# A change to a kernel

A Trainium2 kernel in raw Bass. Each change is traced through the code before it is run; then its result is given, and at the end why.

## The inputs

From the reference program:

~~~python
kernel_name = 'mk_cond_resid_d2_seqx_r4_56b5e0'
_drawn_inputs = setup_inputs
def setup_inputs(seed: int=0):
    np.random.seed(seed)
    _w = jnp.asarray
    def _rec_inputs():
        import jax
        import jax.numpy as jnp
        _rk = jax.random.key(seed)
        x = -0.000125 + 0.9999 * jax.random.normal(jax.random.fold_in(_rk, 1), (128, 64, 512), jnp.float32)
        _lenS = 64 - jax.random.randint(jax.random.fold_in(_rk, 7), (128,), 0, max(1, 64 // 4) + 1, jnp.int32)
        _lenS2 = 64 - jax.random.randint(jax.random.fold_in(_rk, 8), (128,), 0, max(1, 64 // 4) + 1, jnp.int32)
        cond_2048 = 0.000782532 + 0.100527 * jax.random.normal(jax.random.fold_in(_rk, 11), (128, 512), jnp.float32)
        return (x, cond_2048)
    x, cond_2048 = _rec_inputs()
    def _L0_cond_setup():
        import jax, jax.numpy as jnp
        import numpy as np
        key = jax.random.key(seed)
        k1, k2, k3 = jax.random.split(key, 3)
        B, L, D, K = (4, 1024, 512, 4)
        x = jax.random.normal(k1, (B, L, D), dtype=jnp.float32)
        w = jax.random.normal(k2, (K, 1, D), dtype=jnp.float32) * 0.1
        b = jax.random.normal(k3, (D,), dtype=jnp.float32) * 0.1
        return {'x': x, 'w': w, 'b': b}
    _L0_cond_all = _L0_cond_setup()
    _L0_cond_in = {k: v for k, v in _L0_cond_all.items() if k in ('b',)}
    del _L0_cond_all
    def _L1_cond_setup():
        import jax, jax.numpy as jnp
        import numpy as np
        B, T, D = (16, 128, 512)
        key = jax.random.key(seed)
        k0, k1, k2, k3 = jax.random.split(key, 4)
        scale = 1.0 / np.sqrt(D)
        return {'initial_state': jax.random.normal(k0, (B, D), jnp.float32), 'inputs': jax.random.normal(k1, (B, T, D), jnp.float32), 'W_ih': jax.random.normal(k2, (D, 3 * D), jnp.float32) * scale, 'W_hh': jax.random.normal(k3, (D, 3 * D), jnp.float32) * scale, 'b_ih': jnp.zeros((3 * D,), jnp.float32), 'b_hh': jnp.zeros((3 * D,), jnp.float32)}
    _L1_cond_all = _L1_cond_setup()
    _L1_cond_in = {k: v for k, v in _L1_cond_all.items() if k in ('W_ih', 'W_hh', 'b_ih', 'b_hh')}
    del _L1_cond_all
    return {'x': x, 'cond_2048': cond_2048, 'L0_cond_b': _L0_cond_in['b'], 'L1_cond_W_ih': _L1_cond_in['W_ih'], 'L1_cond_W_hh': _L1_cond_in['W_hh'], 'L1_cond_b_ih': _L1_cond_in['b_ih'], 'L1_cond_b_hh': _L1_cond_in['b_hh']}
def setup_inputs(seed=0):
    import zlib
    import numpy as np
    out = dict(_drawn_inputs(seed))
    spreads = {'L1_cond_b_ih': (0.0, 0.1), 'L1_cond_b_hh': (0.0, 0.272)}
    factors = {}
    for name, (base, spread) in spreads.items():
        noise = np.random.default_rng([zlib.crc32(name.encode()), seed]).standard_normal(out[name].shape)
        drawn = base * np.exp(spread * noise) if base else spread * noise
        out[name] = jnp.asarray(drawn.astype(out[name].dtype))
    for name, factor in factors.items():
        out[name] = (out[name] * factor).astype(out[name].dtype)
    return out
~~~

## The kernel

This version passes the check below. Parts that the changes do not touch are left out, as marked.

~~~python
from contextlib import ExitStack
import concourse.bass as bass
from concourse import mybir
P = 128
F32 = mybir.dt.float32
F32R = mybir.dt.float32r
ALU = mybir.AluOpType
ACT = mybir.ActivationFunctionType
KW = 4
BANK = 512
RING = 4
EARLY = 16
POINTS = 10
BULK_FIRST, BULK_LAST = 1, 13
def conv_residual_gru(
    nc: bass.Bass,
    x: bass.AP,
    taps: bass.AP,
    conv_b: bass.AP,
    w_ih: bass.AP,
    w_hh: bass.AP,
    b_ih: bass.AP,
    b_hh: bass.AP,
    out: bass.AP,
):
    B, T, D = x.shape
    K = taps.shape[0]
    NG = w_ih.shape[1]
    assert B == P and 2 * T == P and NG == 3 * D and D == 4 * P == BANK and K == 2 * T and taps.shape[1] == D
    KB = D // P
    R, Z, N = 0, D, 2 * D
    C0 = P // EARLY
    G0 = D // C0
    NB0 = G0 * P // BANK
    QUARTERS = 4
    PAIRS = D // 2
    NBANK = PAIRS // 2
    BLOCK = 4
    NBLOCK = PAIRS // BLOCK
    HL_RING, T_RING = 3, 4
    UNIT = 32
    NUNIT = PAIRS // UNIT
    STAGE = 16
    LATE = T - EARLY
    QUAD = 32
    QUADS = P // QUAD
    def in_order(tile):
        return tile[:, :].rearrange("b (k q r) -> b q k r", k=KB, r=QUAD)
    def gate_in_order(tile):
        return tile[:, :].rearrange("b (q k r) -> b q k r", k=KB, r=QUAD)
    def place_of(ch):
        return ch // QUAD % KB * P + ch // P * QUAD + ch % QUAD
    xres = nc.dram_tensor("xres", [T, D, B], F32, kind="Internal").ap()
    tap_pad = nc.dram_tensor("tap_pad", [2 * EARLY, D], F32, kind="Internal").ap()
    kernel_parts = nc.dram_tensor("kernel_parts", [D, 2, P], F32, kind="Internal").ap()
    top = [2048]
    def place(name, cols, dtype=F32, parts=P):
        t = nc.alloc_sbuf_tensor_at(name, [parts, cols], dtype, offset=top[0])
        top[0] += cols * KW
        return t
    hi, lo, raw, w_at = [], [], [], {}
    for name in ("ih", "hh"):
        w_at[name] = top[0]
# ... lines 64 to 66 left out
        top[0] = lo_at
        raw.append(place(f"w_{name}_raw", KB * NG))
    x_at = top[0]
    x_unit = [place(f"x_unit{n}", B * UNIT) for n in range(2)]
    toep_at = top[0]
    toep_span = place("toep_span", G0 * P, F32R)
    toep_end = top[0]
    TOEP = 2 * BLOCK * P
    toep = [toep_span[:, n * TOEP:(n + 1) * TOEP] for n in range(T_RING)]
    top[0] = toep_at + T_RING * TOEP * KW
    parts = [place(f"x_parts{n}", BLOCK * 2 * B, F32R) for n in range(HL_RING)]
    tmp = [place(f"tmp{n}", 2 * B) for n in range(2)]
    stage = [place(f"stage{n}", STAGE * B) for n in range(2)]
# ... lines 80 to 85 left out
    xT = [xT0, xT1, xT2, xT3]
# ... lines 87 to 90 left out
    bias_early = place("bias_early", G0)
    ident = place("ident", P)
    bias_d = place("bias_d", KB)
    assert top[0] <= nc.SBUF_PARTITION_SIZE_BYTES - 64
    top[0] = x_at
    x_early = place("x_early", B * G0)
    assert top[0] <= toep_at
    top[0] = toep_end
    toep_early = toep_span[:, :].bitcast(F32)
    quarter = [None] * QUARTERS
    for n in reversed(range(QUARTERS)):
        quarter[n] = place(f"early_result{n}", G0 // QUARTERS * B)
    assert top[0] <= gru_end
    top[0] = w_at["hh"]
    k_full = place("k_full", KB * P)
    k_parts = place("k_parts", KB * 2 * P, F32R)
    x_row, h0 = place("x_row", D), place("h0", D)
    x_row_by_k = place("x_row_by_k", D)
    tap_rows = place("tap_rows", D, parts=EARLY)
    tap_zeros = place("tap_zeros", D, parts=EARLY)
    lag0_row = place("lag0_row", 8, parts=EARLY)
    bias_tmp = place("bias_tmp", N)
    assert top[0] <= w_at["hh"] + KB * NG * KW
    ctx = ExitStack()
    with ctx:
        bank = [ctx.enter_context(nc.psum_tensor(f"bank{n}", [P, BANK], F32)) for n in range(8)]
        ps_r, ps_z, ps_in, ps_hn, ps_hT = bank[:5]
        conv_bank = bank[5:]
        ps_x0 = bank[7]
        def sem(name):
            return ctx.enter_context(nc.semaphore(name))
        ident_set = sem("ident_set")
        toep_zeroed = sem("toep_zeroed")
        toep_cleared = sem("toep_cleared")
        tap_rows_loaded = sem("tap_rows_loaded")
        lag0_row_set = sem("lag0_row_set")
        tap_zeros_set = sem("tap_zeros_set")
        tap_rows_ready = sem("tap_rows_ready")
        tap_pad_stored = sem("tap_pad_stored")
        h0_by_k_ready = sem("h0_by_k_ready")
        x_row_by_k_ready = sem("x_row_by_k_ready")
        k_zeroed = sem("k_zeroed")
        h0_loaded = sem("h0_loaded")
        x_row_loaded = sem("x_row_loaded")
        x_row_done = sem("x_row_done")
        x_early_loaded = sem("x_early_loaded")
        toep_early_loaded = sem("toep_early_loaded")
        bias_loaded = sem("bias_loaded")
        conv_bias_loaded = sem("conv_bias_loaded")
        bias_rz_ready = sem("bias_rz_ready")
# ... lines 141 to 147 left out
        w_hi_ready = sem("w_hi_ready")
# ... lines 149 to 153 left out
        early_stored = [sem(f"early_stored{n}") for n in range(QUARTERS)]
# ... lines 155 to 162 left out
        xT_loaded = [sem(f"xT_loaded{n}") for n in range(RING)]
# ... lines 164 to 184 left out
        ROUNDS = T // RING
        PEELED = EARLY // RING
        assert BULK_LAST < EARLY and (BULK_LAST - BULK_FIRST + 1) * POINTS >= NBANK
        def rounds(eng, body):
            for i in range(PEELED):
                for u in range(RING):
                    body(i, u)
            with eng.Fori(PEELED, ROUNDS - 1) as i:
                for u in range(RING):
                    body(i, u)
            for u in range(RING):
                body(ROUNDS - 1, u)
        def last(i, u):
            return not isinstance(i, bass.RuntimeValue) and i == ROUNDS - 1 and u == RING - 1
        def bulk_bank(t, point):
            if isinstance(t, int) and BULK_FIRST <= t <= BULK_LAST:
                m = (t - BULK_FIRST) * POINTS + point
                return m if m < NBANK else None
            return None
        def split_block(t, point):
            m = bulk_bank(t, point)
            if m is None or m % 2 or m // 2 + 2 >= NBLOCK:
                return None
            return m // 2 + 2
        GATES = ((R, Z, N), (R, N, Z))
        W_PARTS = [(w, k, g) for w in range(2) for g in GATES[w] for k in range(KB)]
        def w_cols(k, g):
            return slice(k * NG + g, k * NG + g + D)
        def on_pool(w, k, g):
            return k == KB - 1
        def number(w, k, g):
            before = W_PARTS[:W_PARTS.index((w, k, g)) + 1]
            return sum(on_pool(*part) == on_pool(w, k, g) for part in before)
        def low_weights(eng, w, k, g):
            cols = w_cols(k, g)
            return eng.tensor_tensor(lo[w][:, cols], raw[w][:, cols], hi[w][:, cols].bitcast(F32), ALU.subtract)
        def x_block(j):
            c0 = j % (UNIT // BLOCK) * BLOCK
            unit = j // (UNIT // BLOCK) % 2
            return x_unit[unit][:, :].rearrange("p (b g) -> p g b", g=UNIT)[:, c0:c0 + BLOCK, :]
        def part_block(j, low):
            return parts[j % HL_RING][:, :].rearrange("p (g l b) -> p g l b", l=2, b=B)[:, :, low, :]
        block = ctx.enter_context(nc.Block())
        @block.sync
        def _(sp):
            sp.dma_start(h0[:, :], taps).then_inc(h0_loaded, 16)
            sp.dma_start(tap_rows[:, :], taps[K - EARLY:K, :]).then_inc(tap_rows_loaded, 16)
            sp.dma_start(x_row[:, :], x[:, 0, :]).then_inc(x_row_loaded, 16)
            for c in range(C0):
                sp.dma_start(
                    x_early[c * EARLY:(c + 1) * EARLY, :].rearrange("s (b g) -> s b g", g=G0),
                    x[:, 0:EARLY, c * G0:(c + 1) * G0].rearrange("b s g -> s b g"),
                ).then_inc(x_early_loaded, 16)
            sp.wait_ge(toep_zeroed, 2)
            sp.wait_ge(tap_pad_stored, 16 * 2)
            for c in range(C0):
                first = tap_pad[:, c * G0:(c + 1) * G0]
                sp.dma_start(
                    toep_early[c * EARLY:(c + 1) * EARLY, c * EARLY * G0:(c + 1) * EARLY * G0].rearrange(
                        "s (u g) -> s u g", g=G0),
                    bass.AP(first.tensor, first.offset, [[D, EARLY], [D, EARLY], [1, G0]]),
                ).then_inc(toep_early_loaded, 16)
            def load_weights(w, matrix):
                for g in GATES[w]:
                    for q4 in range(QUADS):
                        sp.dma_start(
                            raw[w][q4 * QUAD:(q4 + 1) * QUAD, :].rearrange("r (k n) -> r k n", k=KB)[:, :, g:g + D],
                            matrix[q4 * P:(q4 + 1) * P, g:g + D].rearrange("(k r) n -> r k n", r=QUAD),
                        ).then_inc(raw_loaded[w][g // D], 16)
            load_weights(0, w_ih)
            for tile, source in ((bias_rz, b_ih[0:N]), (bias_tmp, b_hh[0:N]),
                                 (bias_in, b_ih[N:NG]), (bias_hn, b_hh[N:NG])):
                sp.dma_start(tile[:, :], source.partition_broadcast(P)).then_inc(bias_loaded, 16)
            load_weights(1, w_hh)
            for n in range(QUARTERS):
                sp.wait_ge(early_evicted, (n + 1) * NB0 // QUARTERS)
                per = G0 // QUARTERS
                for c in range(C0):
                    e = place_of(c * G0 + n * per)
                    sp.dma_start(xres[LATE:T, e:e + per, :].rearrange("u g b -> u (g b)"),
                                 quarter[n][c * EARLY:(c + 1) * EARLY, :]).then_inc(early_stored[n], 16)
            def load_xT(u, back):
                sp.dma_start(
                    xT[u][:, :].rearrange("p (k b) -> p k b", b=B),
                    xres[bass.ds(back, 1), :, :].rearrange("o (k p) b -> p (o k) b", p=P),
                ).then_inc(xT_loaded[u], 16)
            def load_x_quarter(unit, b4):
                for c in range(2):
                    ch = unit * 2 * UNIT + c * UNIT
                    bs = slice(b4 * B // 4, (b4 + 1) * B // 4)
                    sp.dma_start(
                        x_unit[unit % 2][c * T:(c + 1) * T, :].rearrange("s (b g) -> s b g", g=UNIT)[:, bs],
                        x[bs, :, ch:ch + UNIT].rearrange("b s g -> s b g"),
                    ).then_inc(x_unit_loaded[unit % 2], 16)
            def load_toep(j):
                unit, g = j * BLOCK // UNIT, j * BLOCK % UNIT
                for c in range(2):
                    ch = unit * 2 * UNIT + c * UNIT + g
                    first = kernel_parts[ch:ch + BLOCK, :, 0:T]
                    source = bass.AP(first.tensor, first.offset, [[1, T], [P, 2 * BLOCK], [1, T]])
                    sp.dma_start(
                        toep[j % T_RING][c * T:(c + 1) * T].bitcast(F32).rearrange(
                            "s (n e) -> s n e", e=P)[:, :, c * T:(c + 1) * T],
                        source,
                    ).then_inc(toep_loaded[j % T_RING], 16)
            def store_stage(n):
                unit, g = n * STAGE // UNIT, n * STAGE % UNIT
                sp.wait_ge(stage_ready, (n + 1) * STAGE // 2)
                for c in range(2):
                    e = place_of(unit * 2 * UNIT + c * UNIT + g)
                    sp.dma_start(xres[0:LATE, e:e + STAGE, :].rearrange("u g b -> u (g b)"),
                                 stage[n % 2][c * T:c * T + LATE, :]).then_inc(stage_stored[n % 2], 16)
            for n in range(QUARTERS):
                sp.wait_ge(early_stored[n], 16 * C0)
            load_xT(1, T - 2)
            sp.wait_ge(early_done, NB0)
            sp.wait_ge(toep_cleared, 1)
            sp.wait_ge(k_parts_stored, 16 * QUADS)
            for b4 in range(4):
                load_x_quarter(0, b4)
            for j in range(T_RING):
                load_toep(j)
            load_xT(2, T - 3)
            load_xT(3, T - 4)
            for b4 in range(4):
                load_x_quarter(1, b4)
            def bulk(t, point):
                m = bulk_bank(t, point)
                if m is None:
                    return
                if m % 2 == 0 and m >= 2 and m // 2 + 3 < NBLOCK:
                    sp.wait_ge(conv_done, m)
                    load_toep(m // 2 + 3)
                if m % 8 == 2 and m > 2:
                    store_stage(m // 8 - 1)
                unit, b4 = (m + 21) // 16, (m + 21) % 16 // 2
                if m % 2 and 2 <= unit < NUNIT and b4 < 4:
                    if b4 == 0:
                        sp.wait_ge(x_lo_ready, (unit - 1) * UNIT // BLOCK)
                    load_x_quarter(unit, b4)
            def store_out(u, t):
                for q4 in range(QUADS):
                    sp.dma_start(
                        out[:, bass.ds(t, 1), :].rearrange("(Q s) o (q e) -> q s Q (o e)", s=QUAD, e=P)[q4],
                        outZ[u % 2][q4 * QUAD:(q4 + 1) * QUAD, :].rearrange("s (Q e) -> s Q e", e=P),
                    ).then_inc(out_stored[u % 2], 16)
            def step(i, u):
                t = i * RING + u
                for point in range(POINTS):
                    bulk(t, point)
                sp.wait_ge(outZ_ready, t + 1)
                store_out(u, t)
                if isinstance(t, int):
                    if t + RING < EARLY:
                        load_xT(u, T - 1 - RING - t)
                    if t == BULK_LAST:
                        store_stage(NBANK * 2 // STAGE - 1)
                        for n in range(2):
                            sp.wait_ge(stage_stored[n], 32 * (PAIRS // STAGE // 2))
                        for late in range(EARLY, t + RING + 1):
                            load_xT(late % RING, T - 1 - late)
# ... lines 346 to 350 left out
            for n in range(2):
                sp.wait_ge(out_stored[n], 16 * QUADS * T // 2)
        @block.gpsimd
        def _(pool):
            nc.gpsimd.memset(ident[:, :], 0.0).then_inc(ident_set, 1)
            pool.wait_ge(ident_set, 1)
            nc.gpsimd.affine_select(out=ident[:, :], in_=ident[:, :], compare_op=ALU.not_equal, fill=1.0, base=0,
                                    pattern=[[-1, P]], channel_multiplier=1).then_inc(ident_set, 1)
            nc.gpsimd.memset(lag0_row[:, :], 0.0).then_inc(lag0_row_set, 1)
            pool.wait_ge(lag0_row_set, 1)
            nc.gpsimd.affine_select(out=lag0_row[:, :], in_=lag0_row[:, :], compare_op=ALU.not_equal, fill=1.0,
                                    base=1 - EARLY, pattern=[[0, 8]], channel_multiplier=1).then_inc(lag0_row_set, 1)
            nc.gpsimd.memset(tap_zeros[:, :], 0.0).then_inc(tap_zeros_set, 1)
            nc.gpsimd.memset(toep_early[:, 5 * G0 * P // 8:], 0.0).then_inc(toep_zeroed, 1)
            nc.gpsimd.memset(k_parts[:, :].bitcast(F32).rearrange("p (k j) -> p k j", j=P)[:, :, T:P],
                             0.0).then_inc(k_zeroed, 1)
            pool.wait_ge(bias_loaded, 16 * 4)
            nc.gpsimd.tensor_tensor(bias_rz[:, :], bias_rz[:, :], bias_tmp[:, :], ALU.add).then_inc(bias_rz_ready, 1)
            for n, (w, k, g) in enumerate(W_PARTS):
                if on_pool(w, k, g):
                    pool.wait_ge(w_hi_ready, n + 1)
                    low_weights(nc.gpsimd, w, k, g).then_inc(w_lo_pool_ready, 1)
            pool.wait_ge(early_done, NB0)
            nc.gpsimd.memset(toep_early[:, 0:T_RING * TOEP], 0.0).then_inc(toep_cleared, 1)
        @block.scalar
        def _(act):
            for q4 in range(QUADS):
                act.dma_start(bias_d[q4 * QUAD:(q4 + 1) * QUAD, :],
                              conv_b[q4 * P:(q4 + 1) * P].rearrange("(k r) -> r k", r=QUAD),
                              allow_slow_non_contiguous=True).then_inc(conv_bias_loaded, 16)
            for c in range(2):
                first = conv_b[c * UNIT:(c + 1) * UNIT]
                act.dma_start(bias_pair[c * T:(c + 1) * T, :].rearrange("s (n g) -> s n g", g=UNIT),
                              bass.AP(first.tensor, first.offset, [[0, T], [2 * UNIT, NUNIT], [1, UNIT]])
                              ).then_inc(conv_bias_loaded, 16)
            for c in range(C0):
                act.dma_start(bias_early[c * EARLY:(c + 1) * EARLY, :],
                              conv_b[c * G0:(c + 1) * G0].partition_broadcast(EARLY)).then_inc(conv_bias_loaded, 16)
            def tap_columns(tile):
                return tile[:, :].rearrange("p (k j) -> p k j", j=P)
            act.wait_ge(tap_zeros_set, 1)
            act.dma_start(tap_pad[EARLY:2 * EARLY, :], tap_zeros[:, :]).then_inc(tap_pad_stored, 16)
            act.wait_ge(tap_rows_ready, 1)
            act.dma_start(tap_pad[0:EARLY, :], tap_rows[:, :]).then_inc(tap_pad_stored, 16)
            act.wait_ge(x_row_loaded, 16)
            nc.scalar.activation(x_row_by_k[:, :].rearrange("b (k q r) -> b q k r", k=KB, r=QUAD),
                                 gate_in_order(x_row), ACT.Copy).then_inc(x_row_by_k_ready, 1)
            act.wait_ge(hT_done, 1)
            act.wait_ge(k_zeroed, 1)
            nc.scalar.activation(tap_columns(k_full)[:, :, 0:T], tap_columns(ps_hT)[:, :, T:P],
                                 ACT.Copy).then_inc(k_full_copied, 1)
            nc.scalar.activation(hT_hi[:, :], ps_hT[:, :], ACT.Copy).then_inc(hT_hi_ready, 1)
            act.wait_ge(k_full_ready, 1)
            nc.scalar.activation(k_parts[:, :].rearrange("p (k l j) -> p k l j", l=2, j=P)[:, :, 0, 0:T],
                                 tap_columns(k_full)[:, :, 0:T], ACT.Copy).then_inc(k_hi_ready, 1)
            act.wait_ge(conv_bias_loaded, 16 * (QUADS + 2 + C0))
            act.wait_ge(x_row_done, 1)
            for k in range(KB):
                nc.scalar.activation(xT[0][:, k * P:(k + 1) * P], ps_x0[:, k * P:(k + 1) * P], ACT.Identity,
                                     bias=bias_d[:, k:k + 1],
                                     scale=k_full[:, k * P + T - 1:k * P + T]).then_inc(y0_ready, 1)
            act.wait_ge(y0_ready, KB)
            nc.scalar.activation(xT_hi[:, :], xT[0][:, :], ACT.Copy).then_inc(xT_hi_ready, 1)
            act.wait_ge(k_lo_ready, 1)
            for q4 in range(QUADS):
# ... lines 416 to 418 left out
            def put_bias(psum, bias, done):
                nc.scalar.activation(psum[:, :], bias, ACT.Copy).then_inc(done, 1)
            def high_weights(which):
                for w, k, g in W_PARTS:
                    if w != which:
                        continue
                    if k == 0:
                        act.wait_ge(raw_loaded[w][g // D], 16 * QUADS)
                    cols = w_cols(k, g)
                    nc.scalar.activation(hi[w][:, cols], raw[w][:, cols], ACT.Copy).then_inc(w_hi_ready, 1)
            high_weights(0)
            act.wait_ge(bias_rz_ready, 1)
# ... lines 431 to 434 left out
            put_bias(ps_hn, bias_hn[:, :], bias_hn_put)
            act.wait_ge(y0_ready, KB)
            act.wait_ge(k_parts_stored, 16 * QUADS)
            high_weights(1)
            def split(j):
                if j is None:
                    return
                if j >= HL_RING:
                    act.wait_ge(conv_done, 2 * (j - HL_RING) + 2)
                unit = j // (UNIT // BLOCK)
                act.wait_ge(x_unit_loaded[unit % 2], 16 * 8 * (unit // 2 + 1))
                nc.scalar.activation(part_block(j, 0), x_block(j), ACT.Copy).then_inc(x_hi_ready, 1)
            def first_half(m):
                if m is None:
                    return
                act.wait_ge(conv_done, m + 1)
                if m >= 2:
                    act.wait_ge(stage_ready, m - 1)
                for pair in range(2):
                    nc.scalar.activation(tmp[m % 2][:, pair * B:(pair + 1) * B],
                                         conv_bank[m % 3][:, pair * 2 * B:pair * 2 * B + B], ACT.Identity,
                                         bias=bias_pair[:, 2 * m + pair:2 * m + pair + 1]).then_inc(tmp_ready, 1)
            def step(i, u):
                t = i * RING + u
                first_half(bulk_bank(t - 1, POINTS - 1))
                if not last(i, u):
                    act.wait_ge(xT_loaded[(u + 1) % RING], 16 * (i + 1))
                    act.wait_ge(gi_done, t + 1)
                    nc.scalar.activation(xT_hi[:, :], xT[(u + 1) % RING][:, :], ACT.Copy).then_inc(xT_hi_ready, 1)
                split(split_block(t, 0))
                first_half(bulk_bank(t, 0))
                if not isinstance(i, bass.RuntimeValue) and t == 0:
                    for n in range(QUARTERS):
                        act.wait_ge(early_stored[n], 16 * C0)
                act.wait_ge(gh_r_done, t + 1)
                nc.scalar.activation(r[:, :], ps_r[:, :], ACT.Sigmoid).then_inc(r_ready, 1)
                if not last(i, u):
# ... lines 472 to 494 left out
                if not last(i, u):
                    act.wait_ge(hT_done, t + 2)
                    nc.scalar.activation(hT_hi[:, :], ps_hT[:, :], ACT.Copy).then_inc(hT_hi_ready, 1)
                first_half(bulk_bank(t, 8))
                if not isinstance(i, bass.RuntimeValue) and t == BULK_FIRST - 1:
# ... lines 500 to 503 left out
        def _(dve):
            def low_part(lo_out, full, hi_in, hi_ready, lo_ready, count):
                dve.wait_ge(hi_ready, count)
                nc.vector.tensor_tensor(lo_out[:, :], full[:, :], hi_in[:, :].bitcast(F32),
                                        ALU.subtract).then_inc(lo_ready, 1)
            dve.wait_ge(h0_loaded, 16)
            nc.vector.tensor_copy(in_order(h), gate_in_order(h0)).then_inc(h0_by_k_ready, 1)
            dve.wait_ge(tap_rows_loaded, 16)
            dve.wait_ge(lag0_row_set, 2)
            nc.vector.tensor_scalar(tap_rows[:, :], tap_rows[:, :], lag0_row[:, 0:1], None,
                                    ALU.add).then_inc(tap_rows_ready, 1)
            nc.vector.memset(toep_early[:, 0:5 * G0 * P // 8], 0.0).then_inc(toep_zeroed, 1)
            dve.wait_ge(k_full_copied, 1)
            lag0 = k_full[:, :].rearrange("p (k j) -> p k j", j=P)[:, :, T - 1:T]
            nc.vector.tensor_scalar(lag0, lag0, 1.0, None, ALU.add).then_inc(k_full_ready, 1)
            low_part(hT_lo, ps_hT, hT_hi, hT_hi_ready, hT_lo_ready, 1)
            dve.wait_ge(k_hi_ready, 1)
            k_pair = k_parts[:, :].rearrange("p (k l j) -> p k l j", l=2, j=P)
            nc.vector.tensor_tensor(k_pair[:, :, 1, 0:T], k_full[:, :].rearrange("p (k j) -> p k j", j=P)[:, :, 0:T],
                                    k_pair[:, :, 0, 0:T].bitcast(F32), ALU.subtract).then_inc(k_lo_ready, 1)
            low_part(xT_lo, xT[0], xT_hi, xT_hi_ready, xT_lo_ready, 1)
            def early_evict(n):
                dve.wait_ge(early_done, n + 1)
                if n == 0:
                    dve.wait_ge(conv_bias_loaded, 16 * (QUADS + 2 + C0))
                per = BANK // B
                g = n * per
                at = n % (NB0 // QUARTERS) * BANK
                nc.vector.tensor_tensor(
                    quarter[n * QUARTERS // NB0][:, at:at + BANK].rearrange("p (g b) -> p g b", b=B),
                    conv_bank[n % 3][:, :].rearrange("p (g b) -> p g b", b=B),
                    bias_early[:, g:g + per].unsqueeze(2).to_broadcast([P, per, B]),
                    ALU.add).then_inc(early_evicted, 1)
            for n, (w, k, g) in enumerate(W_PARTS):
                if n < NB0:
                    early_evict(n)
                if not on_pool(w, k, g):
                    dve.wait_ge(w_hi_ready, n + 1)
                    low_weights(nc.vector, w, k, g).then_inc(w_lo_ready, 1)
            def split(j):
                if j is None:
                    return
                dve.wait_ge(x_hi_ready, j + 1)
                nc.vector.tensor_tensor(part_block(j, 1), x_block(j), part_block(j, 0).bitcast(F32),
                                        ALU.subtract).then_inc(x_lo_ready, 1)
            def second_half(m):
                if m is None:
                    return
                dve.wait_ge(tmp_ready, 2 * (m + 1))
                s = m // (STAGE // 2)
                if m % (STAGE // 2) == 0 and s >= 2:
                    dve.wait_ge(stage_stored[s % 2], 32 * (s // 2))
                at = m % (STAGE // 2) * 2 * B
                nc.vector.tensor_tensor(
# ... lines 558 to 561 left out
            def step(i, u):
# ... lines 563 to 582 left out
                nc.vector.tensor_tensor(q[:, :], z[:, :], q[:, :], ALU.mult).then_inc(z_part_ready, 1)
                dve.wait_ge(z_part_ready, t + 1)
                nc.vector.tensor_tensor(in_order(h), gate_in_order(n_gate), gate_in_order(q), ALU.add).then_inc(h_ready, 1)
                split(split_block(t, 4))
                second_half(bulk_bank(t, 4))
# ... lines 588 to 594 left out
                else:
                    dve.wait_ge(hT_done, t + 2)
                second_half(bulk_bank(t, 8))
                if isinstance(i, bass.RuntimeValue) or t > 0:
                    dve.wait_ge(outZ_ready, t)
                nc.vector.tensor_tensor(outT[:, :].rearrange("p (Q k s) -> p k Q s", k=KB, s=QUAD),
                                        xT[u][:, :].rearrange("p (k Q s) -> p k Q s", k=KB, s=QUAD),
                                        ps_hT[:, :].rearrange("p (k Q s) -> p k Q s", k=KB, s=QUAD),
                                        ALU.add).then_inc(outT_ready, 1)
                dve.wait_ge(outT_ready, t + 1)
                if isinstance(i, bass.RuntimeValue) or t >= 2:
                    dve.wait_ge(out_stored[u % 2], 16 * QUADS * (2 * i + u // 2))
                nc.vector.transpose(outZ[u % 2][:, :], outT[:, :]).then_inc(outZ_ready, 1)
                if not isinstance(i, bass.RuntimeValue) and t == BULK_FIRST - 1:
                    split(0)
# ... lines 610 to 612 left out
        def _(pe):
            def transpose(psum, done, source):
                for k in range(KB):
                    mm = nc.tensor.transpose(psum[:, k * P:(k + 1) * P], source[:, k * P:(k + 1) * P], ident[:, :])
                mm.then_inc(done, 1)
            pe.wait_ge(ident_set, 2)
            pe.wait_ge(h0_by_k_ready, 1)
            transpose(ps_hT, hT_done, h)
            pe.wait_ge(x_row_by_k_ready, 1)
            transpose(ps_x0, x_row_done, x_row_by_k)
            pe.wait_ge(hT_hi_ready, 1)
            for psum in (ps_r, ps_z, ps_in, ps_hn):
                mm = nc.tensor.matmul(psum[:, :], hT_hi[:, 0:P], hT_hi[:, :], start=True, stop=True)
            mm.then_inc(banks_opened, 1)
            pe.wait_ge(toep_early_loaded, 16 * C0)
            pe.wait_ge(x_early_loaded, 16 * C0)
            pe.wait_ge(y0_ready, KB)
            for g in range(G0):
                n, slot = g * B // BANK, g * B % BANK
                if slot == 0 and n >= 3:
                    pe.wait_ge(early_evicted, n - 2)
                mm = nc.tensor.matmul(conv_bank[n % 3][:, slot:slot + B],
                                      toep_early.rearrange("p (m g) -> p g m", g=G0)[:, g, :],
                                      x_early[:, :].rearrange("p (b g) -> p g b", g=G0)[:, g, :],
                                      start=True, stop=True)
                if slot + B == BANK:
                    mm.then_inc(early_done, 1)
            def block_product(psum, part_hi, part_lo, w, gate, k, stop):
                rows = slice(k * P, (k + 1) * P)
                cols = w_cols(k, gate)
                for n, (a, b) in enumerate(((part_hi, hi), (part_hi, lo), (part_lo, hi))):
                    mm = nc.tensor.matmul(psum[:, :], a[:, rows], b[w][:, cols], start=False, stop=stop and n == 2,
                                          skip_group_check=True)
                return mm
            def low_weights_ready(w, k, g):
                pe.wait_ge(w_lo_pool_ready if on_pool(w, k, g) else w_lo_ready, number(w, k, g))
            def bulk(m):
                if m is None:
                    return
                if m >= 3:
                    pe.wait_ge(stage_ready, m - 2)
                elif m == 0:
                    pe.wait_ge(early_evicted, NB0)
                if m % 2 == 0:
                    j = m // 2
                    pe.wait_ge(toep_loaded[j % T_RING], 32 * (j // T_RING + 1))
                    pe.wait_ge(x_lo_ready, j + 1)
                for pair in range(2):
                    j, slot = (2 * m + pair) // BLOCK, (2 * m + pair) % BLOCK
                    for low in range(2):
                        at = (slot * 2 + low) * P
                        mm = nc.tensor.matmul(conv_bank[m % 3][:, pair * 2 * B:(pair + 1) * 2 * B],
                                              toep[j % T_RING][:, at:at + P],
                                              parts[j % HL_RING][:, slot * 2 * B:(slot + 1) * 2 * B],
                                              start=low == 0, stop=low == 1)
                mm.then_inc(conv_done, 1)
            pe.wait_ge(xT_lo_ready, 1)
            for psum, gate, put in ((ps_r, R, bias_r_put), (ps_z, Z, bias_z_put), (ps_in, N, bias_in_put)):
                pe.wait_ge(put, 1)
                for k in range(KB):
                    low_weights_ready(0, k, gate)
                    mm = block_product(psum, xT_hi, xT_lo, 0, gate, k, gate == N and k == KB - 1)
            mm.then_inc(gi_done, 1)
            GROUPS = 6 * KB
# ... lines 677 to 679 left out
                def product(psum, part_hi, part_lo, w, gate, stop, done=None):
                    for k in range(KB):
                        if isinstance(t, int) and t == 0 and w == 1:
                            low_weights_ready(1, k, gate)
                        mm = block_product(psum, part_hi, part_lo, w, gate, k, stop and k == KB - 1)
                        if done is not None and k == KB - 1:
                            mm.then_inc(done, 1)
                        g = group[0]
                        group[0] += 1
                        if g * POINTS // GROUPS != (g + 1) * POINTS // GROUPS:
                            bulk(bulk_bank(t, g * POINTS // GROUPS))
# ... lines 691 to 709 left out
_INS = ["x", "cond_2048", "L0_cond_b", "L1_cond_W_ih", "L1_cond_W_hh", "L1_cond_b_ih", "L1_cond_b_hh"]
_OUTS = [((128, 64, 512), "float32")]
def kernel(**inputs):
# ... lines 713 to 718 left out
    for name in _INS:
        a = _np.ascontiguousarray(inputs[name])
        arrays[f"in_{name}_dram"] = a
        args.append(nc.dram_tensor(f"in_{name}_dram", a.shape, _mybir.dt.from_np(a.dtype), kind="ExternalInput").ap())
    for i, (shape, dtype) in enumerate(_OUTS):
        dt = _mybir.dt.from_np(_np.dtype(dtype))
        args.append(nc.dram_tensor(f"out_{i}_dram", shape, dt, kind="ExternalOutput").ap())
# ... lines 726 to 729 left out
~~~

## The check

Each version is built for the chip and then run in the instruction-level simulator with its race detector on. The run must end, and the outputs must be finite and agree with the reference within bounds. A version can fail by a data race, a semaphore race, a deadlock, NaN or inf, wrong values, a read of memory that it has not written, or a refusal by the build. The simulator fills memory that was never written with NaN and refuses most reads of bytes that still belong to an earlier tile.

## Change 1, to the kernel above

~~~diff
--- before.py
+++ after.py
@@ -50,7 +50,8 @@
         return tile[:, :].rearrange("b (q k r) -> b q k r", k=KB, r=QUAD)
     def place_of(ch):
         return ch // QUAD % KB * P + ch // P * QUAD + ch % QUAD
-    xres = nc.dram_tensor("xres", [T, D, B], F32, kind="Internal").ap()
+    early = nc.dram_tensor("early", [P, G0, B], F32, kind="Internal").ap()
+    xres = nc.dram_tensor("xres", [LATE, D, B], F32, kind="Internal").ap()
     tap_pad = nc.dram_tensor("tap_pad", [2 * EARLY, D], F32, kind="Internal").ap()
     kernel_parts = nc.dram_tensor("kernel_parts", [D, 2, P], F32, kind="Internal").ap()
     top = [2048]
@@ -69,11 +70,9 @@
     x_at = top[0]
     x_unit = [place(f"x_unit{n}", B * UNIT) for n in range(2)]
     toep_at = top[0]
-    toep_span = place("toep_span", G0 * P, F32R)
-    toep_end = top[0]
     TOEP = 2 * BLOCK * P
-    toep = [toep_span[:, n * TOEP:(n + 1) * TOEP] for n in range(T_RING)]
-    top[0] = toep_at + T_RING * TOEP * KW
+    toep_ring = place("toep_ring", T_RING * TOEP, F32R)
+    toep = [toep_ring[:, n * TOEP:(n + 1) * TOEP] for n in range(T_RING)]
     parts = [place(f"x_parts{n}", BLOCK * 2 * B, F32R) for n in range(HL_RING)]
     tmp = [place(f"tmp{n}", 2 * B) for n in range(2)]
     stage = [place(f"stage{n}", STAGE * B) for n in range(2)]
@@ -95,8 +94,8 @@
     top[0] = x_at
     x_early = place("x_early", B * G0)
     assert top[0] <= toep_at
-    top[0] = toep_end
-    toep_early = toep_span[:, :].bitcast(F32)
+    top[0] = toep_at
+    toep_early = place("toep_early", G0 * P)
     quarter = [None] * QUARTERS
     for n in reversed(range(QUARTERS)):
         quarter[n] = place(f"early_result{n}", G0 // QUARTERS * B)
@@ -104,13 +103,18 @@
     top[0] = w_at["hh"]
     k_full = place("k_full", KB * P)
     k_parts = place("k_parts", KB * 2 * P, F32R)
-    x_row, h0 = place("x_row", D), place("h0", D)
     x_row_by_k = place("x_row_by_k", D)
     tap_rows = place("tap_rows", D, parts=EARLY)
     tap_zeros = place("tap_zeros", D, parts=EARLY)
+    tap_blocks = place("tap_blocks", EARLY * G0)
+    in_block = place("in_block", C0)
+    block_rows = place("block_rows", P, parts=C0)
+    conv_b_rows = place("conv_b_rows", G0, parts=C0)
     lag0_row = place("lag0_row", 8, parts=EARLY)
     bias_tmp = place("bias_tmp", N)
     assert top[0] <= w_at["hh"] + KB * NG * KW
+    top[0] = w_at["hh"] + KB * NG * KW
+    x_row, h0 = place("x_row", D), place("h0", D)
     ctx = ExitStack()
     with ctx:
         bank = [ctx.enter_context(nc.psum_tensor(f"bank{n}", [P, BANK], F32)) for n in range(8)]
@@ -120,7 +124,14 @@
         def sem(name):
             return ctx.enter_context(nc.semaphore(name))
         ident_set = sem("ident_set")
-        toep_zeroed = sem("toep_zeroed")
+        toep_early_ready = sem("toep_early_ready")
+        toep_early_dve_ready = sem("toep_early_dve_ready")
+        tap_blocks_loaded = sem("tap_blocks_loaded")
+        in_block_set = sem("in_block_set")
+        block_rows_set = sem("block_rows_set")
+        conv_b_rows_loaded = sem("conv_b_rows_loaded")
+        bias_early_done = sem("bias_early_done")
+        bias_early_ready = sem("bias_early_ready")
         toep_cleared = sem("toep_cleared")
         tap_rows_loaded = sem("tap_rows_loaded")
         lag0_row_set = sem("lag0_row_set")
@@ -134,7 +145,6 @@
         x_row_loaded = sem("x_row_loaded")
         x_row_done = sem("x_row_done")
         x_early_loaded = sem("x_early_loaded")
-        toep_early_loaded = sem("toep_early_loaded")
         bias_loaded = sem("bias_loaded")
         conv_bias_loaded = sem("conv_bias_loaded")
         bias_rz_ready = sem("bias_rz_ready")
@@ -218,6 +228,8 @@
         def low_weights(eng, w, k, g):
             cols = w_cols(k, g)
             return eng.tensor_tensor(lo[w][:, cols], raw[w][:, cols], hi[w][:, cols].bitcast(F32), ALU.subtract)
+        def toep_early_block(c):
+            return toep_early[:, :].rearrange("p (g q u h) -> p q h u g", g=G0, q=QUADS, u=EARLY)[:, c // 2, c % 2]
         def x_block(j):
             c0 = j % (UNIT // BLOCK) * BLOCK
             unit = j // (UNIT // BLOCK) % 2
@@ -227,23 +239,15 @@
         block = ctx.enter_context(nc.Block())
         @block.sync
         def _(sp):
+            sp.dma_start(tap_rows[:, :], taps[K - EARLY:K, :]).then_inc(tap_rows_loaded, 16)
             sp.dma_start(h0[:, :], taps).then_inc(h0_loaded, 16)
-            sp.dma_start(tap_rows[:, :], taps[K - EARLY:K, :]).then_inc(tap_rows_loaded, 16)
             sp.dma_start(x_row[:, :], x[:, 0, :]).then_inc(x_row_loaded, 16)
-            for c in range(C0):
+            for b4 in range(4):
+                bs = slice(b4 * B // 4, (b4 + 1) * B // 4)
                 sp.dma_start(
-                    x_early[c * EARLY:(c + 1) * EARLY, :].rearrange("s (b g) -> s b g", g=G0),
-                    x[:, 0:EARLY, c * G0:(c + 1) * G0].rearrange("b s g -> s b g"),
+                    x_early[:, :].rearrange("p (b g) -> p b g", g=G0)[:, bs],
+                    x[bs, 0:EARLY, :].rearrange("b s (c g) -> (s c) b g", g=G0),
                 ).then_inc(x_early_loaded, 16)
-            sp.wait_ge(toep_zeroed, 2)
-            sp.wait_ge(tap_pad_stored, 16 * 2)
-            for c in range(C0):
-                first = tap_pad[:, c * G0:(c + 1) * G0]
-                sp.dma_start(
-                    toep_early[c * EARLY:(c + 1) * EARLY, c * EARLY * G0:(c + 1) * EARLY * G0].rearrange(
-                        "s (u g) -> s u g", g=G0),
-                    bass.AP(first.tensor, first.offset, [[D, EARLY], [D, EARLY], [1, G0]]),
-                ).then_inc(toep_early_loaded, 16)
             def load_weights(w, matrix):
                 for g in GATES[w]:
                     for q4 in range(QUADS):
@@ -255,19 +259,27 @@
             for tile, source in ((bias_rz, b_ih[0:N]), (bias_tmp, b_hh[0:N]),
                                  (bias_in, b_ih[N:NG]), (bias_hn, b_hh[N:NG])):
                 sp.dma_start(tile[:, :], source.partition_broadcast(P)).then_inc(bias_loaded, 16)
+            sp.wait_ge(h0_by_k_ready, 1)
+            sp.wait_ge(x_row_by_k_ready, 1)
             load_weights(1, w_hh)
             for n in range(QUARTERS):
                 sp.wait_ge(early_evicted, (n + 1) * NB0 // QUARTERS)
                 per = G0 // QUARTERS
-                for c in range(C0):
-                    e = place_of(c * G0 + n * per)
-                    sp.dma_start(xres[LATE:T, e:e + per, :].rearrange("u g b -> u (g b)"),
-                                 quarter[n][c * EARLY:(c + 1) * EARLY, :]).then_inc(early_stored[n], 16)
+                sp.dma_start(early[:, n * per:(n + 1) * per, :].rearrange("m g b -> m (g b)"),
+                             quarter[n][:, :]).then_inc(early_stored[n], 16)
+            def load_early_xT(t):
+                for q4 in range(QUADS):
+                    sp.dma_start(
+                        xT[t % RING][q4 * QUAD:(q4 + 1) * QUAD, :].rearrange("r (k b) -> r k b", b=B),
+                        early.rearrange("(q u h) (l r) b -> q u r (h l) b", q=QUADS, u=EARLY, r=QUAD)[
+                            q4, EARLY - 1 - t],
+                    ).then_inc(xT_loaded[t % RING], 16)
             def load_xT(u, back):
-                sp.dma_start(
-                    xT[u][:, :].rearrange("p (k b) -> p k b", b=B),
-                    xres[bass.ds(back, 1), :, :].rearrange("o (k p) b -> p (o k) b", p=P),
-                ).then_inc(xT_loaded[u], 16)
+                for half in range(QUADS):
+                    sp.dma_start(
+                        xT[u][half * QUAD:(half + 1) * QUAD, :].rearrange("p (k b) -> p k b", b=B),
+                        xres[bass.ds(back, 1), :, :].rearrange("o (k q p) b -> q p (o k) b", p=QUAD, q=QUADS)[half],
+                    ).then_inc(xT_loaded[u], 16)
             def load_x_quarter(unit, b4):
                 for c in range(2):
                     ch = unit * 2 * UNIT + c * UNIT
@@ -295,8 +307,8 @@
                     sp.dma_start(xres[0:LATE, e:e + STAGE, :].rearrange("u g b -> u (g b)"),
                                  stage[n % 2][c * T:c * T + LATE, :]).then_inc(stage_stored[n % 2], 16)
             for n in range(QUARTERS):
-                sp.wait_ge(early_stored[n], 16 * C0)
-            load_xT(1, T - 2)
+                sp.wait_ge(early_stored[n], 16)
+            load_early_xT(1)
             sp.wait_ge(early_done, NB0)
             sp.wait_ge(toep_cleared, 1)
             sp.wait_ge(k_parts_stored, 16 * QUADS)
@@ -304,8 +316,8 @@
                 load_x_quarter(0, b4)
             for j in range(T_RING):
                 load_toep(j)
-            load_xT(2, T - 3)
-            load_xT(3, T - 4)
+            load_early_xT(2)
+            load_early_xT(3)
             for b4 in range(4):
                 load_x_quarter(1, b4)
             def bulk(t, point):
@@ -336,7 +348,7 @@
                 store_out(u, t)
                 if isinstance(t, int):
                     if t + RING < EARLY:
-                        load_xT(u, T - 1 - RING - t)
+                        load_early_xT(t + RING)
                     if t == BULK_LAST:
                         store_stage(NBANK * 2 // STAGE - 1)
                         for n in range(2):
@@ -361,7 +373,10 @@
             nc.gpsimd.affine_select(out=lag0_row[:, :], in_=lag0_row[:, :], compare_op=ALU.not_equal, fill=1.0,
                                     base=1 - EARLY, pattern=[[0, 8]], channel_multiplier=1).then_inc(lag0_row_set, 1)
             nc.gpsimd.memset(tap_zeros[:, :], 0.0).then_inc(tap_zeros_set, 1)
-            nc.gpsimd.memset(toep_early[:, 5 * G0 * P // 8:], 0.0).then_inc(toep_zeroed, 1)
+            nc.gpsimd.tensor_copy(
+                block_rows[:, :].rearrange("c (q u h) -> c q u h", q=QUADS, u=EARLY),
+                ident[0:C0, 0:C0].rearrange("c (q h) -> c q h", q=QUADS).unsqueeze(2).to_broadcast(
+                    [C0, QUADS, EARLY, 2])).then_inc(block_rows_set, 1)
             nc.gpsimd.memset(k_parts[:, :].bitcast(F32).rearrange("p (k j) -> p k j", j=P)[:, :, T:P],
                              0.0).then_inc(k_zeroed, 1)
             pool.wait_ge(bias_loaded, 16 * 4)
@@ -371,9 +386,20 @@
                     pool.wait_ge(w_hi_ready, n + 1)
                     low_weights(nc.gpsimd, w, k, g).then_inc(w_lo_pool_ready, 1)
             pool.wait_ge(early_done, NB0)
-            nc.gpsimd.memset(toep_early[:, 0:T_RING * TOEP], 0.0).then_inc(toep_cleared, 1)
+            nc.gpsimd.memset(toep_ring[:, :].bitcast(F32), 0.0).then_inc(toep_cleared, 1)
         @block.scalar
         def _(act):
+            def tap_columns(tile):
+                return tile[:, :].rearrange("p (k j) -> p k j", j=P)
+            act.wait_ge(tap_zeros_set, 1)
+            act.dma_start(tap_pad[EARLY:2 * EARLY, :], tap_zeros[:, :]).then_inc(tap_pad_stored, 16)
+            act.wait_ge(tap_rows_ready, 1)
+            act.dma_start(tap_pad[0:EARLY, :], tap_rows[:, :]).then_inc(tap_pad_stored, 16)
+            act.dma_start(conv_b_rows[:, :], conv_b.rearrange("(c g) -> c g", g=G0)).then_inc(conv_b_rows_loaded, 16)
+            act.wait_ge(tap_pad_stored, 16 * 2)
+            act.dma_start(tap_blocks[:, :].rearrange("p (u g) -> p u g", g=G0),
+                          bass.AP(tap_pad.tensor, tap_pad.offset, [[G0, P], [D, EARLY], [1, G0]])
+                          ).then_inc(tap_blocks_loaded, 16)
             for q4 in range(QUADS):
                 act.dma_start(bias_d[q4 * QUAD:(q4 + 1) * QUAD, :],
                               conv_b[q4 * P:(q4 + 1) * P].rearrange("(k r) -> r k", r=QUAD),
@@ -383,15 +409,6 @@
                 act.dma_start(bias_pair[c * T:(c + 1) * T, :].rearrange("s (n g) -> s n g", g=UNIT),
                               bass.AP(first.tensor, first.offset, [[0, T], [2 * UNIT, NUNIT], [1, UNIT]])
                               ).then_inc(conv_bias_loaded, 16)
-            for c in range(C0):
-                act.dma_start(bias_early[c * EARLY:(c + 1) * EARLY, :],
-                              conv_b[c * G0:(c + 1) * G0].partition_broadcast(EARLY)).then_inc(conv_bias_loaded, 16)
-            def tap_columns(tile):
-                return tile[:, :].rearrange("p (k j) -> p k j", j=P)
-            act.wait_ge(tap_zeros_set, 1)
-            act.dma_start(tap_pad[EARLY:2 * EARLY, :], tap_zeros[:, :]).then_inc(tap_pad_stored, 16)
-            act.wait_ge(tap_rows_ready, 1)
-            act.dma_start(tap_pad[0:EARLY, :], tap_rows[:, :]).then_inc(tap_pad_stored, 16)
             act.wait_ge(x_row_loaded, 16)
             nc.scalar.activation(x_row_by_k[:, :].rearrange("b (k q r) -> b q k r", k=KB, r=QUAD),
                                  gate_in_order(x_row), ACT.Copy).then_inc(x_row_by_k_ready, 1)
@@ -403,7 +420,14 @@
             act.wait_ge(k_full_ready, 1)
             nc.scalar.activation(k_parts[:, :].rearrange("p (k l j) -> p k l j", l=2, j=P)[:, :, 0, 0:T],
                                  tap_columns(k_full)[:, :, 0:T], ACT.Copy).then_inc(k_hi_ready, 1)
-            act.wait_ge(conv_bias_loaded, 16 * (QUADS + 2 + C0))
+            act.wait_ge(bias_early_done, 1)
+            nc.scalar.activation(bias_early[:, :], conv_bank[1][:, 0:G0], ACT.Copy).then_inc(bias_early_ready, 1)
+            act.wait_ge(tap_blocks_loaded, 16)
+            act.wait_ge(in_block_set, 1)
+            for c in range(C0 // 2):
+                nc.scalar.activation(toep_early_block(c), tap_blocks[:, :].rearrange("p (u g) -> p u g", g=G0),
+                                     ACT.Identity, scale=in_block[:, c:c + 1]).then_inc(toep_early_ready, 1)
+            act.wait_ge(conv_bias_loaded, 16 * (QUADS + 2))
             act.wait_ge(x_row_done, 1)
             for k in range(KB):
                 nc.scalar.activation(xT[0][:, k * P:(k + 1) * P], ps_x0[:, k * P:(k + 1) * P], ACT.Identity,
@@ -435,6 +459,8 @@
             put_bias(ps_hn, bias_hn[:, :], bias_hn_put)
             act.wait_ge(y0_ready, KB)
             act.wait_ge(k_parts_stored, 16 * QUADS)
+            act.wait_ge(toep_early_ready, C0 // 2)
+            act.wait_ge(toep_early_dve_ready, C0 // 2)
             high_weights(1)
             def split(j):
                 if j is None:
@@ -458,14 +484,14 @@
                 t = i * RING + u
                 first_half(bulk_bank(t - 1, POINTS - 1))
                 if not last(i, u):
-                    act.wait_ge(xT_loaded[(u + 1) % RING], 16 * (i + 1))
+                    act.wait_ge(xT_loaded[(u + 1) % RING], 16 * QUADS * (i + 1))
                     act.wait_ge(gi_done, t + 1)
                     nc.scalar.activation(xT_hi[:, :], xT[(u + 1) % RING][:, :], ACT.Copy).then_inc(xT_hi_ready, 1)
                 split(split_block(t, 0))
                 first_half(bulk_bank(t, 0))
                 if not isinstance(i, bass.RuntimeValue) and t == 0:
                     for n in range(QUARTERS):
-                        act.wait_ge(early_stored[n], 16 * C0)
+                        act.wait_ge(early_stored[n], 16)
                 act.wait_ge(gh_r_done, t + 1)
                 nc.scalar.activation(r[:, :], ps_r[:, :], ACT.Sigmoid).then_inc(r_ready, 1)
                 if not last(i, u):
@@ -512,7 +538,9 @@
             dve.wait_ge(lag0_row_set, 2)
             nc.vector.tensor_scalar(tap_rows[:, :], tap_rows[:, :], lag0_row[:, 0:1], None,
                                     ALU.add).then_inc(tap_rows_ready, 1)
-            nc.vector.memset(toep_early[:, 0:5 * G0 * P // 8], 0.0).then_inc(toep_zeroed, 1)
+            dve.wait_ge(ident_set, 2)
+            nc.vector.reduce_sum(in_block[:, :], ident[:, :].rearrange("p (s c) -> p c s", c=C0),
+                                 mybir.AxisListType.X).then_inc(in_block_set, 1)
             dve.wait_ge(k_full_copied, 1)
             lag0 = k_full[:, :].rearrange("p (k j) -> p k j", j=P)[:, :, T - 1:T]
             nc.vector.tensor_scalar(lag0, lag0, 1.0, None, ALU.add).then_inc(k_full_ready, 1)
@@ -521,11 +549,16 @@
             k_pair = k_parts[:, :].rearrange("p (k l j) -> p k l j", l=2, j=P)
             nc.vector.tensor_tensor(k_pair[:, :, 1, 0:T], k_full[:, :].rearrange("p (k j) -> p k j", j=P)[:, :, 0:T],
                                     k_pair[:, :, 0, 0:T].bitcast(F32), ALU.subtract).then_inc(k_lo_ready, 1)
+            dve.wait_ge(tap_blocks_loaded, 16)
+            dve.wait_ge(in_block_set, 1)
+            for c in range(C0 // 2, C0):
+                nc.vector.tensor_scalar(toep_early_block(c), tap_blocks[:, :].rearrange("p (u g) -> p u g", g=G0),
+                                        in_block[:, c:c + 1], None, ALU.mult).then_inc(toep_early_dve_ready, 1)
             low_part(xT_lo, xT[0], xT_hi, xT_hi_ready, xT_lo_ready, 1)
             def early_evict(n):
                 dve.wait_ge(early_done, n + 1)
                 if n == 0:
-                    dve.wait_ge(conv_bias_loaded, 16 * (QUADS + 2 + C0))
+                    dve.wait_ge(bias_early_ready, 1)
                 per = BANK // B
                 g = n * per
                 at = n % (NB0 // QUARTERS) * BANK
@@ -624,15 +657,20 @@
             for psum in (ps_r, ps_z, ps_in, ps_hn):
                 mm = nc.tensor.matmul(psum[:, :], hT_hi[:, 0:P], hT_hi[:, :], start=True, stop=True)
             mm.then_inc(banks_opened, 1)
-            pe.wait_ge(toep_early_loaded, 16 * C0)
-            pe.wait_ge(x_early_loaded, 16 * C0)
+            pe.wait_ge(conv_b_rows_loaded, 16)
+            pe.wait_ge(block_rows_set, 1)
+            nc.tensor.matmul(conv_bank[1][:, 0:G0], block_rows[:, :], conv_b_rows[:, :], start=True,
+                             stop=True).then_inc(bias_early_done, 1)
+            pe.wait_ge(toep_early_ready, C0 // 2)
+            pe.wait_ge(toep_early_dve_ready, C0 // 2)
+            pe.wait_ge(x_early_loaded, 16 * 4)
             pe.wait_ge(y0_ready, KB)
             for g in range(G0):
                 n, slot = g * B // BANK, g * B % BANK
                 if slot == 0 and n >= 3:
                     pe.wait_ge(early_evicted, n - 2)
                 mm = nc.tensor.matmul(conv_bank[n % 3][:, slot:slot + B],
-                                      toep_early.rearrange("p (m g) -> p g m", g=G0)[:, g, :],
+                                      toep_early[:, g * P:(g + 1) * P],
                                       x_early[:, :].rearrange("p (b g) -> p g b", g=G0)[:, g, :],
                                       start=True, stop=True)
                 if slot + B == BANK:
~~~

### Trace

1. The hunks in order:
   - DRAM: new `early` [128, 64, 128]; `xres` shrinks to [48, 512, 128].
   - SBUF: `toep_span` splits into `toep_ring` and `toep_early`, both at `toep_at`. `tap_blocks`, `in_block`, `block_rows` and `conv_b_rows` are added at `w_at["hh"]`. `x_row` and `h0` move up by KB*NG*KW.
   - Semaphores: eight are added; `toep_zeroed` and `toep_early_loaded` go.
   - Sync: `x_early` loads in (s c) partition order with four DMAs. The Toeplitz DMAs go. Two waits precede `load_weights(1, w_hh)`. The early store is one DMA per quarter. `load_early_xT` is new, and `load_xT` is four DMAs.
   - Pool: copy into `block_rows`; the clear is on `toep_ring`.
   - Scalar: tap stores move first, then the `tap_blocks` load, the `bias_early` copy, four Toeplitz blocks and new wait counts.
   - Vector: `in_block` reduction, four Toeplitz blocks, new bias wait.
   - Tensor: a bias product in `conv_bank[1]`, new waits, contiguous stationary operand.

2. Constants: C0=8, G0=64, NB0=16, LATE=48. `LATE` is assigned before `xres`, so the name exists. The last store uses `xres[0:LATE]`. The first late load has index T-1-16=47, the last row of the smaller tensor.

3. Contraction order. `x_early` takes `"b s (c g) -> (s c) b g"`: strides 512 (s) and 64 (c, count 8) merge, giving [128, 32, 64] per quarter of b. Partition p = 8s+c. `tap_blocks` reads offset 64p + 512u + g, which is `tap_pad[s+u, 64c+g]`; its largest row is 30 of 32. The partitions of the two operands agree.

4. Is the zero structure kept without the memsets? `in_block[p, c]` sums ident[p, 8s+c] over s, so it is 1 exactly when p%8 = c. `toep_early_block(c)` picks q=c//2, h=c%2 of columns (g q u h) and leaves [128, 16, 64], the shape of `tap_blocks`. Scalar writes c=0..3, Vector c=4..7, and together they fill all 8192 columns. Rows of other blocks become finite times 0. The two engines write disjoint elements (m below 64 and from 64 up). Column `g*P + m` is what the tensor slice `toep_early[:, g*P:(g+1)*P]` reads. No NaN remains.

5. Output order. Row m=(q u h) holds block c=2q+h. The channel is 128q+64h+32l+r, so `place_of` gives k=2h+l and partition 32q+r. `load_early_xT` puts `r (h l) b` of quarter q4 into partitions 32*q4+r. The h stride of 8192 is twice the l stride of 4096, so the group merges to count 4. Index u = 15-t matches the old back index T-1-t = LATE+u. For t=1, u=14; for t=15, u=0. Values agree.

6. Bias. `block_rows[c', (q u h)]` is ident[c', 2q+h], shape [8, 4, 16, 2] with a zero-step broadcast. The product with `conv_b_rows` [8, 64] gives conv_b[64c+g] in [128, 64] fp32, within one bank. Does the Pool copy read `ident` too soon? No wait on `ident_set` 2 precedes it, but `pool.wait_ge(lag0_row_set, 1)` does, on a memset issued after the ident select. The GPSIMD page of the Trainium skill says completion needs all eight cores, including idle ones, and each core takes instructions in turn. That completion therefore covers the select. The read also touches only partitions 0-7, core 0's own.

7. Bank `conv_bank[1]` (bank 6): the product increments `bias_early_done`, Scalar waits for it and copies. The early loop rewrites the bank at g=4. Before the loop PE waits `y0_ready` KB and `toep_early_ready` 4, both incremented by later Scalar instructions; the PSUM page describes that queue as strict FIFO with updates on completion. `x_row` transposes use bank 7, drained by the four y0 activations. Vector reads `bias_early` after `bias_early_ready`.

8. Space at `w_at["hh"]`: 512+1024+512+512+512+1024+8+128+64+8+1024 = 5328 columns against 6144, so 3264 bytes remain. Before `high_weights(1)` overwrites them: `tap_blocks` and `in_block` are covered by both Toeplitz waits, `block_rows` and `conv_b_rows` by `bias_early_done`, `tap_rows` and `tap_zeros` by `tap_pad_stored` 32, `bias_tmp` by `bias_rz_ready`, and `k_full` and `k_parts` by `k_lo_ready` and `k_parts_stored`. `x_row_by_k` is covered by `x_row_done`.

9. `h0` and `x_row` now start where the hi region ends; the placement lines 64-66 are left out, but `top[0] = lo_at` before raw points to the raw/lo area of w_hh. Would the weight load overwrite them? `sp.wait_ge(h0_by_k_ready, 1)` and `sp.wait_ge(x_row_by_k_ready, 1)` stand ahead of it, and those two copies are their only readers.

10. Overlays: `toep_early` is 32768 bytes from `toep_at`, `toep_ring` the first 16384. The ring memset follows `early_done` 16, and ring loads follow `toep_cleared`. Quarters still start at `toep_at`+32768. `x_unit` loads also follow `early_done`.

11. Counts. Each xT load adds 64; Scalar waits 64*(i+1). Step 0 needs one load of xT[1], which holds. Step 3 needs one of xT[0], the load for t=4. Step 15 needs four: 4, 8, 12, 16, and load 16 is issued at t=13. `early_stored` gets 16 from one DMA and both printed waits ask 16; all four quarters are stored before `load_early_xT(1)`. `conv_bias_loaded` reaches 16*6, as waited. `x_early_loaded` reaches 64. Any further use in step's omitted lines cannot be seen.

12. Deadlock search. Scalar first needs `tap_rows_ready`: Vector gives it after `h0_loaded`, `tap_rows_loaded` and `lag0_row_set` 2, none of which depends on Scalar. Vector then waits `ident_set` 2, then `k_full_copied`, given after `hT_done` and `k_zeroed`. Scalar waits `bias_early_done`; PE reaches that product after `hT_hi_ready`, already issued by Scalar, the `conv_b_rows` DMA and Pool's copy. Vector's blocks need only `tap_blocks_loaded` and its own reduction; `xT_hi_ready` follows from y0. The chain PE, early_done, eviction closes forward. Sync's new waits are met by the first Scalar and Vector copies.

13. Legality: `reduce_sum` has fp32 input [128, 8, 16] to [128, 8] along X. The Identity activation uses a [P,1] scale and default bias, as Sigmoid does on default bias. Vector uses a [P,1] pointer scalar at partition 0. Pool touches SBUF only. The DMAs that the change adds or rewrites have at most three dims with contiguous last runs.

14. Weighing: no fault has been found. The riskiest new access is the w_hh load over `h0` and `x_row`, closed by `sp.wait_ge(x_row_by_k_ready, 1)` and its twin; next is the unguarded ident read, closed by the `lag0_row_set` wait. The forecast is that the version should pass, with residual doubt from left-out lines.

Verdict before the run: it passes the check (chance of passing: 86 in 100).

### Result

The version passed the check. It also gave the right result on a Trainium2 chip.

## Why change 1 passed

A near version failed with a data race:

~~~text
RaceCondition: Single-core race (core 0)
WRITE(w_hh_hi_52) without proper synchronization with prior op READ(tap_blocks_99) which is DVE instruction #10, but this WRITE is only synchronized with DVE instructions through #6.
Prior Instruction I-2101 : DVE TensorScalarPtr out=[dt.float32@toep_early_89_set+97:[[8192, 128], [2, 16], [128, 64]]] in=[dt.float32@tap_blocks_99_set:[[1024, 128], [1, 1024]], dt.float32@in_block_100_set+7:[[8, 128], [1, 1]]] op0=AluOpType.mult reverse0=False op1=AluOpType.bypass reverse1=False apply_transpose=False is_tensor_scalar_addr=False is_scalar_tensor_tensor=False is_tensor_tensor_scan=False negate_second_output=False  update:S[toep_early_dve_ready]++1
[cut]
~~~

From that version to this one:

~~~diff
--- before.py
+++ after.py
@@ -460,4 +460,6 @@
             act.wait_ge(y0_ready, KB)
             act.wait_ge(k_parts_stored, 16 * QUADS)
+            act.wait_ge(toep_early_ready, C0 // 2)
+            act.wait_ge(toep_early_dve_ready, C0 // 2)
             high_weights(1)
             def split(j):
~~~

`tap_blocks` and `in_block` are new tiles inside the range from `w_at["hh"]`, which `high_weights(1)` later fills through `hi[1]`. Their readers are four Scalar activations and four Vector `tensor_scalar` instructions. `act.wait_ge(toep_early_dve_ready, C0 // 2)` makes Scalar wait for all four Vector reads before it writes there.

The near version lacks that wait and the `toep_early_ready` wait beside it. Its message names WRITE(w_hh_hi_52) against READ(tap_blocks_99) by DVE #10. The output offset 97 = 3*32+1 and `in_block` column 7 identify c=7, the last Vector block. Counting Vector instructions gives the h copy, tap add, `reduce_sum`, lag0 add, `hT_lo` and `k_lo` as 1 to 6, then blocks 7 to 10. "only synchronized with DVE instructions through #6" is thus the order that reached Scalar through `k_lo_ready`.

The rule is in the message: a write over another engine's read needs proper synchronization with that engine's instructions through that read, which here comes by a semaphore. The architecture page agrees that engines synchronize only through semaphores. The message shows only the Vector pair. What the `toep_early_ready` wait alone prevents is not run.

The trace in hindsight. The forecast was right. Step 8 decided it: it matched every temporary but `lag0_row` to a wait ahead of `high_weights(1)`, with both Toeplitz waits for `tap_blocks` and `in_block`. The only reader of `lag0_row` outside Pool is the Vector tap add, which Scalar's wait on `tap_rows_ready` covers. Its sum recounts to 5328 of 6144 columns, 3264 bytes free. Step 14 ranked the `h0`/`x_row` overlay as riskiest, while the near version's run failed on the pair that step 8 closed.

Step 1 is false where it says `x_row` and `h0` "move up by KB*NG*KW". `x_row` now begins at `w_at["hh"]` plus 24576 bytes and `h0` 2048 bytes further; each moved by 18432 bytes. Step 12 is inexact where it says "Scalar first needs `tap_rows_ready`": Scalar first waits for `tap_zeros_set`, which Pool gives without waiting on Scalar, so its conclusion stands.

Step 9 rested on left-out placement lines, and step 11 left open uses in omitted parts of step. The passing result settles both for the simulator, and the chip's output was also right.

To carry over. When new temporaries are placed under a buffer that is filled later, list every engine that reads each one, and check that the filling engine's waits, directly or through another engine's waits, cover the last read of each, since a wait on an earlier instruction of that engine's queue does not cover later reads.
